# A change to a kernel

A Trainium2 kernel in raw Bass. Each change is traced through the code before it is run; then its result is given, and at the end why.

## The inputs

From the reference program:

~~~python
kernel_name = 'mk_early_fusion_d1_tok_img1024_r4_38bcdd'
~~~

The reference program's inputs, by name, type and shape:

~~~text
x: float32 [64, 3, 84, 84]
txt: float32 [64, 77, 256]
L0_tok_W: float32 [768, 256]
L0_attn_Wq: float32 [256, 256]
L0_attn_Wk: float32 [256, 256]
L0_attn_Wv: float32 [256, 256]
L0_attn_gq: float32 [16]
L0_attn_gk: float32 [16]
L0_attn_Wo: float32 [256, 256]
L0_attn_bo: float32 [256]
L0_attn_ln_w: float32 [256]
L0_attn_ln_b: float32 [256]
L0_ffn_Wg: float32 [256, 8]
L0_ffn_W1: float32 [8, 256, 1024]
L0_ffn_b1: float32 [8, 1024]
L0_ffn_W2: float32 [8, 1024, 256]
L0_ffn_b2: float32 [8, 256]
~~~

## The kernel

This version passes the check below. Parts that the changes do not touch are left out, as marked.

~~~python
from contextlib import ExitStack
import numpy as np
import concourse.bass as bass
from concourse import mybir
F32 = mybir.dt.float32
BF16 = mybir.dt.bfloat16
I32 = mybir.dt.int32
U32 = mybir.dt.uint32
ALU = mybir.AluOpType
ACT = mybir.ActivationFunctionType
AX = mybir.AxisListType
P = 128
B, C_IN, IMG, PATCH = 64, 3, 84, 16
# ... lines 14 to 16 left out
N = N_PATCH + N_TXT
D = 256
KC = D // P
# ... lines 20 to 22 left out
HEADS, HD = 16, 16
THRESH, SHARP = 0.29514, 15.0
LN_EPS, NORM_EPS = 1e-05, 1e-12
E, F = 8, 1024
FC = F // P
CAP = 2 * 2 * TOKENS // E
PAIR = 2
SLOTS = B // PAIR
# ... lines 31 to 36 left out
QKV = 2 * D + D + 2 * HEADS
GATE_AT, OUT_AT, BIASES = 2 * D, 2 * D + 2 * HEADS, 2 * D + 2 * HEADS + D
WCH = 1024
WCHUNKS = 2 * E * KC
TILE, PARTS = 256, 2
FULL, HALVES = 50, 9
TILES = FULL + HALVES
# ... lines 44 to 56 left out
    def settle(self):
        self.eng.wait_ge(self.sem, self.base + self.n)
# ... lines 59 to 80 left out
    for (sem, _), value in zip(waits, values):
# ... lines 82 to 96 left out
        yield steps.mark(nc.vector.scalar_tensor_tensor(out=t, in0=t, scalar=-0.5, in1=x, op0=ALU.mult, op1=ALU.mult))
        last = nc.vector.scalar_tensor_tensor(out=y, in0=t, scalar=1.5, in1=y, op0=ALU.add, op1=ALU.mult)
        yield steps.mark(last) if n < NEWTON_ROUNDS - 1 else last.then_inc(done, 1)
def prepare_and_tokenise(nc, m, dram):
    DEPTH, LOADS = 4, -(-B * N_PATCH // P)
    width = lambda c: min(P, B * N_PATCH - P * c)
    with ExitStack() as ctx:
        sb = lambda n, s, d: ctx.enter_context(nc.sbuf_tensor(n, s, d))
        sem = lambda n: ctx.enter_context(nc.semaphore(n))
# ... lines 106 to 119 left out
        bias = sb("bias", [P, E * D // P], F32)
# ... lines 121 to 127 left out
        ps_tok = [ctx.enter_context(nc.psum_tensor(f"ps_tok{i}", [P, 512], F32)) for i in range(2)]
        ps_bias = ctx.enter_context(nc.psum_tensor("ps_bias", [P, 512], F32))
# ... lines 130 to 155 left out
        def _(sp):
# ... lines 157 to 183 left out
        def _(pool):
# ... lines 185 to 196 left out
        def _(act):
# ... lines 198 to 207 left out
        def _(pe):
            for c in range(LOADS):
# ... lines 210 to 214 left out
                for i, (x, w, f) in enumerate(parts):
                    if c == 0 and f % FIRST == 0:
                        pe.wait_ge(w_tok_ready, f // FIRST + 1)
                    mm = nc.tensor.matmul(ps_tok[c % 2][0:width(c), 0:D], chunk(x, c)[:, width(c) * f:width(c) * (f + 1)], w[:, f, :],
                                          start=i == 0, stop=i == len(parts) - 1)
                mm.then_inc(group_done, 1)
                if c == 6:
                    pe.wait_ge(ln_b_ready, 1)
                    for kc in range(KC):
                        mm = nc.tensor.matmul(ps_bias[:, :], ln_b_cols[:, kc, :], w_raw[:, kc, :], start=kc == 0, stop=kc == KC - 1)
                    mm.then_inc(bias_done, 1)
        @block.vector
        def _(dve):
# ... lines 228 to 230 left out
            def split_biases():
                dve.wait_ge(w_in, 16 * 10)
                dve.wait_ge(consts_in, 16 * 2)
                for i in range(3):
                    rest = bias if i == 0 else bias_rest
                    ins = nc.vector.tensor_copy(bias_parts[:, i], rest[:])
# ... lines 237 to 275 left out
            for half in range(2):
# ... lines 277 to 279 left out
                nc.vector.tensor_tensor(w_tok_lo[:, part], w_tok[:, part], w_tok_hi[:, part], ALU.subtract).then_inc(w_tok_ready, 1)
                if half == 0:
                    dve.wait_ge(hi_ready, 1)
                    nc.vector.tensor_tensor(chunk(pat_lo, 0), chunk(pat, 0), chunk(pat_hi, 0), ALU.subtract).then_inc(lo_ready, 1)
            for c in range(1, LOADS):
# ... lines 285 to 287 left out
                nc.vector.tensor_tensor(chunk(pat_lo, c), chunk(pat, c), chunk(pat_hi, c), ALU.subtract).then_inc(lo_ready, 1)
# ... lines 289 to 301 left out
def plan_tiles(nc, m, st, small, large, planned):
# ... lines 303 to 307 left out
    first, second, count, halves, full, shift_in, rest = [room(E) for _ in range(7)]
    whole_i, pairs_i = [room(E).bitcast(I32) for _ in range(2)]
    before = [room(E * E).rearrange("p (a b) -> p a b", a=E) for _ in range(2)]
    begin, end, v_start, v_left = [[room(E) for _ in range(2)] for _ in range(4)]
    any_, expert, start, left, rows = [room(TILES) for _ in range(5)]
# ... lines 313 to 318 left out
    def assign(i, tiles, size, from_start, from_left):
# ... lines 320 to 323 left out
        st.mark(v.scalar_tensor_tensor(out=v_start[i], in0=begin[i], scalar=float(-size), in1=from_start, op0=ALU.mult, op1=ALU.add))
        st.mark(v.scalar_tensor_tensor(out=v_left[i], in0=begin[i], scalar=float(size), in1=from_left, op0=ALU.mult, op1=ALU.add))
# ... lines 326 to 332 left out
        st.mark(v.scalar_tensor_tensor(out=rows[:, tiles], in0=m.tile_no[:, 0:n], scalar=float(size), in1=any_[:, tiles], op0=ALU.mult, op1=ALU.mult))
# ... lines 334 to 340 left out
        for h in range(PARTS):
            ins = st.mark(v.tensor_tensor(m.valid[:, tiles, h], left[:, tiles], m.pos_p[:, h:h + 1].to_broadcast([P, n]), ALU.is_gt))
# ... lines 343 to 348 left out
        yield st.mark(v.scalar_tensor_tensor(out=halves, in0=full, scalar=-2.0, in1=halves, op0=ALU.mult, op1=ALU.add))
# ... lines 350 to 358 left out
    yield st.mark(v.scalar_tensor_tensor(out=second, in0=second, scalar=0.0, in1=n2, op0=ALU.max, op1=ALU.min))
# ... lines 360 to 377 left out
def fusion_attention(nc, m, dram):
    PROJ, ATT, OUT, ROUTE = 2, 3, 4, 5
# ... lines 380 to 386 left out
    for placed_in, (first, n) in place_in.items():
# ... lines 388 to 391 left out
    cols_of = lambda first, n: slice(PAIR * (first % GROUP), PAIR * (first % GROUP + n))
    with ExitStack() as ctx:
        sb = lambda n, s, d: ctx.enter_context(nc.sbuf_tensor(n, s, d))
        sem = lambda n: ctx.enter_context(nc.semaphore(n))
        pb = lambda n: ctx.enter_context(nc.psum_tensor(n, [P, 512], F32))
        h = sb("h", [P, 2, PAIR, D], F32)
        h_again = sb("h_again", [P, PAIR, D], F32)
        stats = sb("stats", [P, 2, PAIR, 6], F32)
        mv = sb("mv", [P, 2, PAIR, 2], F32)
        squares = sb("squares", [P, NCOLS], F32)
        inv = sb("inv", [P, 2, NCOLS], F32)
        inv_t = sb("inv_t", [P, NCOLS], F32)
        x1 = sb("x1", [P, PAIR, D], F32)
        x2 = sb("x2", [P, PAIR, D], F32)
        qk_sq = sb("qk_sq", [P, PAIR, 2 * D], F32)
        qk4 = qk_sq.rearrange("p g (b c) -> p g b c", b=PAIR)
# ... lines 408 to 414 stand in the diff
        sig = sb("sig", [P, PAIR, 2, 2, KC * 2, N], F32)
        vg = sb("vg", [P, PAIR, D + 2 * HEADS], F32)
# ... lines 417 to 423 stand in the diff
        w_stage = sb("w_stage", [P, 2, WCH], F32)
        logits = sb("logits", [P, GB, E], F32)
        mask1 = sb("mask1", [P, GB, E], F32)
        mask2 = sb("mask2", [P, GB, E], F32)
        ex = sb("ex", [P, GB, E], F32)
        sg = sb("sg", [P, 2, GB, E], F32)
        top = sb("top", [P, GB, 8], F32)
        masks = sb("masks", [P, GB, 2, E], BF16)
        places = sb("places", [P, GB, 2, E], F32)
        entry = sb("entry", [P, GB, 2, 2], F32)
        slot_f = top[:, :, 4:6]
# ... lines 435 to 450 stand in the diff
        q = {n: sem(n) for n in names}
        scattered = [sem(f"scattered{i}") for i in range(len(SIZES))]
        h_loaded = [sem(f"h_loaded{i}") for i in range(2)]
        w_loaded = [sem(f"w_loaded{i}") for i in range(2)]
        out_stored = [sem(f"out_stored{i}") for i in range(2)]
        block = ctx.enter_context(nc.Block())
        late = lambda x, n: x >= n
        def known(s):
# ... lines 459 to 462 left out
        def rows_of_x2(g):
            return x1 if g == LAST else x2
# ... lines 465 to 474 left out
        def _(sp):
# ... lines 476 to 480 left out
            def slot(s, k, ok):
                o = s - OUT
                if ok(0, SLOTS):
                    if late(s, 2):
                        sp.wait_ge(q["w_hi_ready"], s - 1)
                        sp.wait_ge(q["w_lo_ready"], s - 1)
                    sp.dma_start(w_stage[:, s % 2], dram["w_ffn"][bass.ds(s, 1)].rearrange("o p c -> p (o c)")).then_inc(w_loaded[s % 2], 16)
                if ok(OUT, SLOTS):
                    sp.wait_ge(q["h2_ready"], o + 1)
                    sp.dma_start(rows_of(dram["out"], o), h2[0:N, o % 2]).then_inc(out_stored[o % 2], 16)
                if ok(OUT - 1, SLOTS):
                    load(h_again, o + 1, q["h_again_loaded"])
                if ok(OUT + 1, SLOTS):
                    sp.wait_ge(q["x2_ready"], o)
                    sp.dma_start(rows_of(dram["xln"], o - 1), rows_of_x2(o - 1)[0:N]).then_inc(q["xln_stored"], 16)
                if ok(-2, SLOTS):
                    sp.wait_ge(q["x1_ready"], s + 1)
                    load(h[:, s % 2], s + 2, h_loaded[s % 2])
            run(sp, slot)
            for i in range(2):
                sp.wait_ge(out_stored[i], 16 * SLOTS // 2)
            sp.wait_ge(q["xln_stored"], 16 * SLOTS)
# ... lines 503 to 509 left out
        def _(pe):
            def transposes(src, done):
                for b in range(PAIR):
                    for kc in range(KC):
                        mm = nc.tensor.transpose(xT_ps[:, b, kc, :], src[0:N, b, kc * P:(kc + 1) * P], m.ident_f[0:N, 0:N])
                mm.then_inc(done, 1)
            def product(out, at, b, hi, lo, cols, first=True):
                parts = [(x, w, kc) for kc in range(KC) for x, w in ((0, hi), (1, hi), (0, lo))]
                for i, (x, w, kc) in enumerate(parts):
                    mm = nc.tensor.matmul(out, x1T[:, at, b, x, kc, :], w[:, kc, cols], start=first and i == 0, stop=i == len(parts) - 1,
                                          skip_group_check=not first)
                return mm
            def exact(out, lhsT, b, w, cols, first=True):
                for kc in range(KC):
                    mm = nc.tensor.matmul(out, lhsT[:, b, kc, :], w[:, kc, cols], start=first and kc == 0, stop=kc == KC - 1, skip_group_check=not first)
                return mm
            def ranks(first, n):
                nb = PAIR * n
                mk = masks[0:N, cols_of(first, n)].rearrange("n b c e -> n (b c e)")
                add = lambda out, lhs, rhs, start, stop: nc.tensor.matmul(out, lhs, rhs, start=start, stop=stop, skip_group_check=True)
                add(rank_ps(n), m.tri[0:N, :], mk, True, False)
                for back in range(1, nb):
                    add(rank_ps(n)[:, back * W:], m.ones[0:N, :], mk[:, 0:(nb - back) * W], False, back == nb - 1)
                for b in range(nb):
                    mm = add(count_ps(n), m.ones[0:N, :], mk[:, b * W:(b + 1) * W], b == 0, b == nb - 1)
                mm.then_inc(q["pos_done"], n)
            def slot(s, k, ok):
                p, a, o, r = s - PROJ, s - ATT, s - OUT, s - ROUTE
                has_p, has_a, has_o, has_r = ok(PROJ, SLOTS), ok(ATT, SLOTS), ok(OUT, SLOTS), ok(ROUTE, SLOTS)
# ... lines 539 to 579 stand in the diff
                    if b == 0:
                        pe.wait_ge(q["x1T_hi"], p + 1)
                        pe.wait_ge(q["x1T_lo"], p + 1)
                    if late(p, 1):
                        pe.wait_ge(q["qn_ready"], 2 * p + b - 1)
                    if b == 1 and s in place_in:
                        pe.wait_ge(q["pos_read"], sum(place_in[s]))
                    nc.tensor.matmul(bQK[b][0:N, :], m.ones[:, 0:N], m.bias_rows[:, 0:GATE_AT], start=True, stop=False, skip_group_check=True)
                    product(bQK[b][0:N, :], p % 2, b, m.w_hi, m.w_lo, slice(0, 2 * D), first=False).then_inc(q["qk_done"], 1)
                def project_v(b):
                    n = 2 * p + b
                    if late(n, 1):
# ... lines 592 to 611 stand in the diff
                    pe.wait_ge(q["qn_ready"], 2 * min(p, SLOTS))
                    if not has_p:
                        pe.wait_ge(q["pos_read"], first)
# ... lines 615 to 653 stand in the diff
        @block.scalar
        def _(act):
            def slot(s, k, ok):
                p, a, o = s - PROJ, s - ATT, s - OUT
                has_p, has_a, has_o = ok(PROJ, SLOTS), ok(ATT, SLOTS), ok(OUT, SLOTS)
# ... lines 659 to 688 stand in the diff
                        if late(p, 1):
                            act.wait_ge(q["inv_ready"], s)
                    nc.scalar.activation(qk_sq[0:N, b], bQK[b][0:N, :], ACT.Square).then_inc(q["sq_ready"], 1)
                def keep_x2(b):
                    n = o - 1
                    if b == 0:
                        act.wait_ge(q["x2_shift_ready"], n + 1)
                        if n == LAST:
                            act.wait_ge(q["x1T_done"], SLOTS)
                        elif late(n, 1):
                            act.wait_ge(q["xln_stored"], 16 * n)
                            act.wait_ge(q["x2T_done"], n)
                    ins = nc.scalar.activation(rows_of_x2(n)[0:N, b], h2[0:N, n % 2, b], ACT.Identity, bias=x2_shift[0:N, b:b + 1],
# ... lines 702 to 746 stand in the diff
                    act.wait_ge(q["ex_ready"], first + n)
                    nc.scalar.activation(sg[0:N, 0, cols], ex[0:N, cols], ACT.Sigmoid)
                    nc.scalar.activation(sg[0:N, 1, cols], ex[0:N, cols], ACT.Sigmoid, scale=-1.0).then_inc(q["sg_ready"], n)
            act.wait_ge(q["bias_set"], 1)
            run(act, slot)
        @block.gpsimd
        def _(pool):
            nc.gpsimd.memset(sig_bias[:], -THRESH * SHARP).then_inc(q["bias_set"], 1)
            nc.gpsimd.memset(v_pad[:], 0.0).then_inc(q["pad_zero"], 1)
            pool.wait_ge(q["pad_zero"], 1)
            def slot(s, k, ok):
                for c, done in scatter_in[s]:
                    wait_before_dma(pool, (q["pad_zero"], 1), (q["entry_ready"], done))
                    for b in range(PAIR * (c % GROUP), PAIR * (c % GROUP + 1)):
                        for i in range(2):
                            nc.gpsimd.indirect_dma_start(dram["table"], bass.IndirectOffsetOnAxis(ap=slot_i[0:N, b, i:i + 1], axis=0),
# ... lines 763 to 765 left out
        def _(dve):
# ... lines 767 to 782 left out
            def route(first, n):
# ... lines 784 to 791 left out
                yield v.tensor_tensor(X, L, best, ALU.subtract).then_inc(q["ex_ready"], n)
            def read_ranks(first, n):
# ... lines 794 to 796 left out
                v.tensor_tensor(places[0:N, cols_of(first, n)].rearrange("n b c e -> n b (c e)"), rank_ps(n)[0:N, :].rearrange("n (b w) -> n b w", w=W),
                                m.placed[0:N].unsqueeze(1).to_broadcast([N, nb, W]), ALU.add).then_inc(q["pos_read"], n)
            def place(first, n):
# ... lines 800 to 827 left out
                yield v.tensor_tensor(entry[0:N, cols, :, 1], top[0:N, cols, 2:4], col(6).to_broadcast([N, nb, 2]), ALU.mult).then_inc(q["entry_ready"], n)
            def slot(s, k, ok):
                p, a, o, r = s - PROJ, s - ATT, s - OUT, s - ROUTE
                has_p, has_a, has_o, has_r = ok(PROJ, SLOTS), ok(ATT, SLOTS), ok(OUT, SLOTS), ok(ROUTE, SLOTS)
                now, was = inv[0:N, k % 2], inv[0:N, (k + 1) % 2]
                def normalise(b):
                    if late(p, 1):
                        dve.wait_ge(q["qkT_done"], 2 * p + b - 1)
                    v.tensor_tensor(qn[0:N, b].rearrange("n (h d) -> n h d", d=HD), bQK[b][0:N, :].rearrange("n (h d) -> n h d", d=HD),
                                    now[:, NQK + b * 2 * HEADS:NQK + (b + 1) * 2 * HEADS].unsqueeze(2).to_broadcast([N, 2 * HEADS, HD]),
                                    ALU.mult).then_inc(q["qn_ready"], 1)
                def sum_squares(b):
                    dve.wait_ge(q["sq_ready"], 2 * p + b + 1)
                    at = NQK + b * 2 * HEADS
# ... lines 842 to 855 stand in the diff
                    dve.wait_ge(q["v_copied"], 2 * a + 2)
                    st.mark(v.tensor_tensor(gate[0:N], vg[0:N, :, D:], was[:, NQK:NV2].rearrange("n (b h) -> n b h", b=PAIR), ALU.mult))
                if ok(0, SLOTS):
                    dve.wait_ge(h_loaded[s % 2], 32 * (s // 2 + 1))
                    for b in range(PAIR):
                        st.mark(v.bn_stats(stats[0:N, 0, b], h[0:N, s % 2, b]))
                if has_a:
                    st.settle()
                    v.tensor_copy(gate_q[0:N], gate[0:N, :, 0:HEADS].unsqueeze(3).to_broadcast([N, PAIR, HEADS, HD])).then_inc(q["gate_q_ready"], 1)
                    v.tensor_tensor(gate[0:N, :, HEADS:], gate[0:N, :, HEADS:], ln_undo[0:N, a % RING].unsqueeze(2).to_broadcast([N, PAIR, HEADS]),
                                    ALU.mult).then_inc(q["gate_ready"], 1)
                    dve.wait_ge(q["gate_ready"], a + 1)
                    if late(a, 1):
                        dve.wait_ge(q["col_done"], 2 * a)
                    for b in range(PAIR):
                        ins = v.tensor_tensor(
                            v_pad[0:N, b, :, 0:3:2, :], vg[0:N, b, 0:D].rearrange("n (j u d) -> n j u d", u=2, d=HD),
                            gate[0:N, b, HEADS:].rearrange("n (j u) -> n j u", u=2).unsqueeze(3).to_broadcast([N, HALF, 2, HD]), ALU.mult)
                    ins.then_inc(q["vgate_ready"], 1)
                if ok(1, SLOTS):
                    dve.wait_ge(q["w_hi_ready"], s)
                    v.tensor_tensor(m.w_ffn_lo[:, bass.ds(s - 1, 1)].rearrange("p o c -> p (o c)"), w_stage[:, (s - 1) % 2],
# ... lines 878 to 901 stand in the diff
                    for b in range(PAIR):
                        st.mark(v.bn_aggr(mv[0:N, 1, b], stats[0:N, 1, b]))
                st.settle()
                if ok(0, SLOTS):
                    st.mark(v.tensor_scalar(squares[0:N, NV1:NR2], mv[0:N, 0, :, 1], LN_EPS, None, ALU.add))
                if has_o:
                    st.mark(v.tensor_scalar(squares[0:N, NV2:NV1], mv[0:N, 1, :, 1], LN_EPS, None, ALU.add))
                if ok(0, SLOTS):
                    st.settle()
                    st.do(v.reciprocal(squares[0:N, NR2:NCOLS], squares[0:N, NV1:NR2]))
                    st.do(v.tensor_tensor(squares[0:N, NR2:NCOLS], squares[0:N, NR2:NCOLS], mv[0:N, 0, :, 1], ALU.mult))
                    st.mark(v.tensor_scalar(squares[0:N, NR2:NCOLS], squares[0:N, NR2:NCOLS], LN_EPS, None, ALU.add))
                if has_p:
                    sum_squares(1)
                    st.settle()
                    st.mark(v.tensor_scalar(squares[0:N, NQK:NV2], squares[0:N, NQK:NV2], NORM_EPS * NORM_EPS, None, ALU.max))
                chains = []
                if ok(0, SLOTS) or has_p or has_o:
                    chains.append(inverse_sqrt(nc, st, q["inv_ready"], now, squares[0:N], inv_t[0:N]))
                if s in choose_in:
                    dve.wait_ge(q["lg_read"], sum(choose_in[s]))
                    chains.append(route(*choose_in[s]))
                if s in place_in:
                    chains.append(place(*place_in[s]))
                if s == TOTAL - 1:
# ... lines 927 to 934 stand in the diff
                    dve.wait_ge(q["inv_ready"], s + 1)
                if has_o:
                    if late(o, 1):
                        dve.wait_ge(q["x2_ready"], o)
                    v.scalar_tensor_tensor(out=x2_shift[0:N], in0=mv[0:N, 1, :, 0], scalar=-1.0, in1=now[:, NV2:NV1],
                                           op0=ALU.mult, op1=ALU.mult).then_inc(q["x2_shift_ready"], 1)
# ... lines 941 to 961 stand in the diff
            st.settle()
def first_row(eng, m, t, rows):
    return eng.value_load(m.tile_info[0:1, 1, bass.ds(t, 1)], min_val=0, max_val=E * ROWS - rows)
def load_tab(eng, m, dram, start, at, n):
    eng.dma_start(m.tab[:, at, 0:n], dram["table"][bass.ds(start, P * n), :].rearrange("(h p) c -> p h c", p=P)).then_inc(m.tab_in[at], 16)
def expert_tiles(nc, m, dram):
    UP, DOWN = 1, 2
    TOTAL = TILES + DOWN
    LOOP_FROM, UNROLL = 4, 2
    with ExitStack() as ctx:
        sb = lambda n, s, d: ctx.enter_context(nc.sbuf_tensor(n, s, d))
        sem = lambda n: ctx.enter_context(nc.semaphore(n))
        pb = lambda n: ctx.enter_context(nc.psum_tensor(n, [P, 512], F32))
# ... lines 975 to 996 left out
        late = lambda v, n: not isinstance(v, int) or v >= n
# ... lines 998 to 1012 left out
        def _(sp):
# ... lines 1014 to 1023 left out
        def _(pool):
# ... lines 1025 to 1030 left out
            def slot(s, k, ok):
                d = s - DOWN
                if ok(0, TILES):
                    wait_before_dma(pool, (q["b2_in"], 16), (q["ids_ready"], s + 1), *([(q["turned"], s - 1)] if late(s, 2) else []))
# ... lines 1035 to 1042 left out
        def _(pe):
            pe.wait_ge(q["b2_in"], 16)
            def slot(s, k, ok):
# ... lines 1046 to 1048 left out
                if ok(UP, TILES):
# ... lines 1050 to 1053 left out
                    for c in range(KC):
                        for h in range(row_parts(u)):
                            mm = nc.tensor.transpose(x_ps[:, c, h * P:(h + 1) * P], x[:, (k - UP) % 2, h, c * P:(c + 1) * P], m.ident_f)
                    mm.then_inc(q["turned"], 1)
                if ok(DOWN, TILES):
# ... lines 1059 to 1061 left out
                    for h in range(row_parts(d)):
                        rows = slice(h * P, (h + 1) * P)
                        out = bY[at][:, h * D:(h + 1) * D]
                        nc.tensor.matmul(out, m.ones[:], b2_rows[:, bass.ds(e_down, 1), :].rearrange("p o d -> p (o d)"), start=True, stop=False)
                        for f in range(FC):
                            if h == 0 and f % 2 == 0:
                                pe.wait_ge(q["act_ready"], (FC // 2) * d + f // 2 + 1)
                            for a, w in ((act_hi, m.w_ffn_hi), (act_lo, m.w_ffn_hi), (act_hi, m.w_ffn_lo)):
                                rhs = w[:, bass.ds(2 * e_down + (2 * E + f // 4), 1), (f % 4) * D:(f % 4 + 1) * D].rearrange("p o d -> p (o d)")
                                mm = nc.tensor.matmul(out, a[:, at, f, rows], rhs, start=False, stop=f == FC - 1 and w is m.w_ffn_lo)
                    mm.then_inc(q["down_done"], 1)
                if ok(UP, TILES):
# ... lines 1074 to 1076 left out
                    for b in range(FC // 2):
                        if late(u, 1):
                            pe.wait_ge(q["gelu_ready"], (FC // 2) * (u - 1) + b + 1)
                        for f in range(2):
                            parts = [(p, w, kc) for kc in range(KC) for p, w in ((0, m.w_ffn_hi), (1, m.w_ffn_hi), (0, m.w_ffn_lo))]
                            for i, (p, w, kc) in enumerate(parts):
                                lhs = w[:, bass.ds(2 * e_up + kc, 1), (2 * b + f) * P:(2 * b + f + 1) * P].rearrange("p o d -> p (o d)")
                                mm = nc.tensor.matmul(bH[b][:, f * TILE:f * TILE + P * row_parts(u)], lhs, xT[:, at, p, kc, 0:P * row_parts(u)],
                                                      start=i == 0, stop=i == len(parts) - 1)
                        mm.then_inc(q["up_done"], 1)
            run(pe, None, slot)
        @block.scalar
        def _(act):
            def slot(s, k, ok):
                u = s - UP
                if ok(UP, TILES):
# ... lines 1093 to 1099 left out
                    for b in range(FC // 2):
# ... lines 1101 to 1103 left out
                        for f in range(2):
                            ins = nc.scalar.activation(act_f[:, 2 * b + f, cols], bH[b][:, f * TILE:f * TILE + P * row_parts(u)], ACT.Gelu,
                                                       bias=m.b1[:, bass.ds(e * FC + (2 * b + f), 1)])
# ... lines 1107 to 1109 left out
        def _(dve):
# ... lines 1111 to 1148 left out
            def weigh(d, at):
                dve.wait_ge(q["down_done"], d + 1)
                for h in range(row_parts(d)):
                    ins = v.tensor_scalar(y[:, at, h], bY[at][:, h * D:(h + 1) * D], weight[:, at, h:h + 1], None, ALU.mult)
# ... lines 1153 to 1180 left out
        sb = lambda n, s, d: ctx.enter_context(nc.sbuf_tensor(n, s, d))
        self.w_ffn_hi = sb("w_ffn_hi", [P, WCHUNKS, WCH], BF16)
        self.w_ffn_lo = sb("w_ffn_lo", [P, WCHUNKS, WCH], BF16)
        self.w_hi = sb("w_hi", [P, KC, QKV], BF16)
        self.w_lo = sb("w_lo", [P, KC, QKV], BF16)
        self.w_out = sb("w_out", [P, KC, D], F32)
        self.w_gate = sb("w_gate", [P, KC, E], F32)
        self.bias_rows = sb("bias_rows", [P, BIASES], BF16)
        self.b1 = sb("b1", [P, E * FC], F32)
        self.tri = sb("tri", [P, P], BF16)
        self.ones = sb("ones", [P, P], BF16)
# ... lines 1192 to 1203 left out
        self.ident_f, self.tri_f, self.rev_e, self.index_e = at["ident_f"], at["tri_f"], at["rev_e"], at["index_e"]
        self.sign, self.centre, self.centre_e = at["sign"], at["centre"], at["centre_e"]
        self.first_tokens, self.pos_p, self.away = at["first_tokens"], at["pos_p"], at["away"]
        self.below, self.tile_no, self.odd = at["below"], at["tile_no"], at["odd"]
def build(nc, dram):
    dram = dict(dram)
    dram["tok"] = nc.dram_tensor("tok_rows", [B * N_PATCH, D], F32, kind="Internal").ap()
    dram["bias_parts"] = nc.dram_tensor("bias_part_rows", [3, E * D], BF16, kind="Internal").ap()
# ... lines 1212 to 1218 left out
def kernel(**inputs):
# ... lines 1220 to 1225 left out
    rows = lambda w: w.reshape(KC, P, -1).transpose(1, 0, 2)
# ... lines 1227 to 1253 left out
~~~

## The check

Each version is built for the chip and then run in the instruction-level simulator with its race detector on. The run must end, and the outputs must be finite and agree with the reference within bounds. A version can fail by a data race, a semaphore race, a deadlock, NaN or inf, wrong values, a read of memory that it has not written, or a refusal by the build. The simulator fills memory that was never written with NaN and refuses most reads of bytes that still belong to an earlier tile. The race detector takes semaphore waits and drains, with what follows from them, as order. Queue order serves between TensorE's matmuls and transposes, except in the row-tile case below; on another engine it does not order a compute instruction's write after an earlier compute instruction's read, whatever the distance. It also counts as data races, when nothing orders them, two engines on one PSUM bank and 32-partition quadrant, reads included; two matmuls from different row tiles of one tiling mode into one bank and quadrant; and two Pool instructions in which different Q7 cores both read or both write the same 16 partitions, the cores being counted from each operand's start partition. A wait on an engine's compute instruction covers its earlier compute instructions. Most reads of SBUF or PSUM bytes last written under another tensor's name are refused, padding included.

## Change 1, to the kernel above

~~~diff
--- before.py
+++ after.py
@@ -408,7 +408,7 @@
         x1T = sb("x1T", [P, 2, PAIR, 2, KC, N], BF16)
         qn = sb("qn", [P, PAIR, 2 * D], F32)
         qkT = sb("qkT", [P, PAIR, 2 * KC, N], F32)
-        odd_qT = sb("odd_qT", [P, PAIR, KC, N], F32)
+        odd_qT = sb("odd_qT", [P, KC, N], F32)
         ln_scale = sb("ln_scale", [P, PAIR], F32)
         ln_undo = sb("ln_undo", [P, RING, PAIR], F32)
         x2_shift = sb("x2_shift", [P, PAIR], F32)
@@ -417,7 +417,7 @@
         gate = sb("gate", [P, PAIR, 2 * HEADS], F32)
         gate_q = sb("gate_q", [P, PAIR, HEADS, HD], F32)
         v_pad = sb("v_pad", [P, PAIR, HALF, 3, HD], F32)
-        cg = sb("cg", [P, KC, N], F32)
+        cg = sb("cg", [P, PAIR, KC, N], F32)
         cT = sb("cT", [P, PAIR, KC, N], F32)
         h2 = sb("h2", [P, 2, PAIR, D], F32)
         x2T = sb("x2T", [P, PAIR, KC, N], F32)
@@ -435,16 +435,16 @@
         slot_i = sb("slot_i", [P, GB, 2], U32)
         sums = sb("sums", [P, 2 * E], F32)
         sig_bias = sb("sig_bias", [P, 1], F32)
-        bT, bQK0, bQK1, bV, bKT, bC = [pb(n) for n in ("bT", "bQK0", "bQK1", "bV", "bKT", "bC")]
-        bS = ctx.enter_context(nc.psum_tensor("bS", [P, 2, 512], F32))
+        bT, bQK0, bQK1, bVC = [pb(n) for n in ("bT", "bQK0", "bQK1", "bVC")]
+        bS = ctx.enter_context(nc.psum_tensor("bS", [P, 4, 512], F32))
         bQK = [bQK0, bQK1]
         xT_ps = bT[:, 0:PAIR * KC * N].rearrange("p (b k n) -> p b k n", b=PAIR, k=KC)
-        qkT_ps = bKT[:, 0:2 * KC * N].rearrange("p (c n) -> p c n", c=2 * KC)
+        qkT_ps = bT[:, 0:2 * KC * N].rearrange("p (c n) -> p c n", c=2 * KC)
         lg_ps = bT[:, 4 * N:4 * N + PAIR * E]
         W = 2 * E
         rank_ps, count_ps = lambda n: bQK1[:, 0:PAIR * n * W], lambda n: bQK1[:, GB * W:(GB + 1) * W]
-        names = """x1_ready x1T_done x1T_hi x1T_lo qk_done v_done v_copied sq_ready inv_ready
-            qn_ready qkT_done qkT_ready score_done sig_ready gate_ready gate_q_ready x2_shift_ready vgate_ready
+        names = """x1_shift_ready x1_ready x1T_done x1T_hi x1T_lo qk_done v_done v_copied sq_ready inv_ready
+            qn_ready qkT_done qkT_ready score_done sig_ready gate_ready gate_q_ready gates_done x2_shift_ready vgate_ready
             col_done cg_ready c_ready wo_done h2_ready x2_ready xln_stored x2T_done x2T_ready lg_done
             lg_read masks_ready pos_done pos_read entry_ready w_hi_ready w_lo_ready dve_steps2
             pad_zero bias_set ex_ready sg_ready h_again_loaded planned""".split()
@@ -539,41 +539,52 @@
                 def turn(b):
                     n = 2 * a + b
                     pe.wait_ge(q["qn_ready"], n + 1)
-                    if late(n, 1):
+                    if b == 0:
+                        pe.wait_ge(q["x1T_lo"], min(s - 1, SLOTS))
+                        if ok(ROUTE + 1, SLOTS):
+                            pe.wait_ge(q["lg_read"], r)
+                    else:
                         pe.wait_ge(q["qkT_ready"], n)
                     for c in range(2 * KC):
                         mm = nc.tensor.transpose(qkT_ps[:, c, :], qn[0:N, b, c * P:(c + 1) * P], m.ident_f[0:N, 0:N])
                     mm.then_inc(q["qkT_done"], 1)
-                def scores(pair, b, half):
+                def scores(pair, b):
                     n = 2 * pair + b
                     pe.wait_ge(q["qkT_ready"], n + 1)
-                    if late(n, 1) or half:
-                        pe.wait_ge(q["sig_ready"], 2 * n + half)
+                    if late(n, 1):
+                        pe.wait_ge(q["sig_ready"], 2 * n)
                     for c in range(KC):
                         for odd in range(2):
-                            for u in range(2):
-                                first = 2 * HD * (2 * half + u)
-                                rows = slice(first, first + HD * (1 + odd))
-                                mm = nc.tensor.matmul(bS[0:N, u, (2 * c + odd) * N:(2 * c + odd + 1) * N], qkT[rows, b, KC + c, :],
-                                                      (odd_qT if odd else qkT)[rows, b, c, :], start=True, stop=True)
+                            for g in range(4):
+                                rows = slice(2 * HD * g, 2 * HD * g + HD * (1 + odd))
+                                mm = nc.tensor.matmul(bS[0:N, g, (2 * c + odd) * N:(2 * c + odd + 1) * N], qkT[rows, b, KC + c, :],
+                                                      odd_qT[rows, c, :] if odd else qkT[rows, b, c, :], start=True, stop=True)
                                 if c == KC - 1 and odd:
                                     mm.then_inc(q["score_done"], 1)
+                def expand_gates():
+                    pe.wait_ge(q["gate_q_ready"], a + 1)
+                    pe.wait_ge(q["x1T_lo"], min(s, SLOTS))
+                    pe.wait_ge(q["qkT_ready"], 2 * a + 2)
+                    for b in range(PAIR):
+                        for kc in range(KC):
+                            mm = nc.tensor.matmul(xT_ps[:, b, kc, :], gate_q[0:N, b].rearrange("n h d -> n (h d)")[:, kc * P:(kc + 1) * P],
+                                                  m.ident_f[0:N, 0:N], start=True, stop=True, skip_group_check=True)
+                    mm.then_inc(q["gates_done"], 1)
                 def collapse(pair, b):
                     n = 2 * pair + b
                     if b == 0:
-                        pe.wait_ge(q["gate_q_ready"], pair + 1)
-                    if late(n, 1):
+                        pe.wait_ge(q["vgate_ready"], pair + 1)
+                        if has_p:
+                            pe.wait_ge(q["v_copied"], 2 * p + 2)
+                        elif has_o:
+                            pe.wait_ge(q["h2_ready"], o + 1)
+                    else:
                         pe.wait_ge(q["c_ready"], n)
-                    for kc in range(KC):
-                        mm = nc.tensor.matmul(bC[:, (2 + kc) * N:(3 + kc) * N], gate_q[0:N, b].rearrange("n h d -> n (h d)")[:, kc * P:(kc + 1) * P],
-                                              m.ident_f[0:N, 0:N], start=True, stop=True, skip_group_check=True)
-                    if b == 0:
-                        pe.wait_ge(q["vgate_ready"], pair + 1)
                     pe.wait_ge(q["sig_ready"], 2 * n + 2)
                     for c in range(KC):
                         for odd in range(2):
                             for j in range(4):
-                                mm = nc.tensor.matmul(bC[32 * j:32 * j + 32, c * N:(c + 1) * N], v_pad[0:N, b, 4 * c + j, odd:odd + 2, :].rearrange("n x d -> n (x d)"),
+                                mm = nc.tensor.matmul(bVC[32 * j:32 * j + 32, c * N:(c + 1) * N], v_pad[0:N, b, 4 * c + j, odd:odd + 2, :].rearrange("n x d -> n (x d)"),
                                                       sig[0:N, b, j // 2, j % 2, 2 * c + odd, :], start=odd == 0, stop=odd == 1, skip_group_check=True)
                     mm.then_inc(q["col_done"], 1)
                 def project_qk(b):
@@ -592,20 +603,16 @@
                         pe.wait_ge(q["v_copied"], n)
                     if b == 0 and has_o:
                         pe.wait_ge(q["h2_ready"], o + 1)
-                    product(bV[0:N, 0:D + 2 * HEADS], p % 2, b, m.w_hi, m.w_lo, slice(2 * D, QKV))
-                    nc.tensor.matmul(bV[0:N, D:D + 2 * HEADS], m.ones[:, 0:N], m.bias_rows[:, GATE_AT:OUT_AT], start=False, stop=True,
+                    product(bVC[0:N, 0:D + 2 * HEADS], p % 2, b, m.w_hi, m.w_lo, slice(2 * D, QKV))
+                    nc.tensor.matmul(bVC[0:N, D:D + 2 * HEADS], m.ones[:, 0:N], m.bias_rows[:, GATE_AT:OUT_AT], start=False, stop=True,
                                      skip_group_check=True).then_inc(q["v_done"], 1)
                 if has_a:
                     turn(0)
                 if has_p:
                     project_qk(0)
-                if ok(1, SLOTS):
-                    pe.wait_ge(q["x1_ready"], s)
-                    if ok(ROUTE + 1, SLOTS):
-                        pe.wait_ge(q["lg_read"], r)
-                    transposes(x1, q["x1T_done"])
                 if has_a:
-                    scores(a, 0, 0)
+                    turn(1)
+                    scores(a, 0)
                 if s in place_in:
                     first, n = place_in[s]
                     pe.wait_ge(q["masks_ready"], first + n)
@@ -615,39 +622,44 @@
                     ranks(first, n)
                 if has_o:
                     pe.wait_ge(q["v_copied"], 2 * min(p, SLOTS))
-                    if late(o, 1) and not has_p:
-                        pe.wait_ge(q["h2_ready"], o)
-                    nc.tensor.matmul(bV[0:N, :], m.ones[:, 0:N], m.bias_rows[:, OUT_AT:BIASES].unsqueeze(1).to_broadcast([P, PAIR, D]), start=True, stop=False,
+                    pe.wait_ge(q["c_ready"], 2 * o + 2)
+                    nc.tensor.matmul(bVC[0:N, :], m.ones[:, 0:N], m.bias_rows[:, OUT_AT:BIASES].unsqueeze(1).to_broadcast([P, PAIR, D]), start=True, stop=False,
                                      skip_group_check=True)
-                    pe.wait_ge(q["c_ready"], 2 * o + 2)
                     for b in range(PAIR):
-                        mm = exact(bV[0:N, b * D:(b + 1) * D], cT, b, m.w_out, slice(0, D), first=False)
+                        mm = exact(bVC[0:N, b * D:(b + 1) * D], cT, b, m.w_out, slice(0, D), first=False)
                     mm.then_inc(q["wo_done"], 1)
-                if has_a:
-                    scores(a, 0, 1)
+                if ok(1, SLOTS):
+                    pe.wait_ge(q["x1_ready"], s)
+                    if has_a:
+                        pe.wait_ge(q["qkT_ready"], 2 * a + 2)
+                    elif late(s, 2):
+                        pe.wait_ge(q["x1T_lo"], s - 1)
+                    transposes(x1, q["x1T_done"])
                 if has_p:
                     project_qk(1)
+                    project_v(0)
                 if has_a:
-                    turn(1)
-                    collapse(a, 0)
-                    scores(a, 1, 0)
+                    scores(a, 1)
+                    expand_gates()
+                if has_p:
+                    project_v(1)
                 if has_r:
                     pe.wait_ge(q["x2_ready"], r + 1)
                     pe.wait_ge(q["x1T_lo"], min(s, SLOTS))
+                    if has_a:
+                        pe.wait_ge(q["cg_ready"], a + 1)
+                    elif late(r, 1):
+                        pe.wait_ge(q["lg_read"], r)
+                    transposes(rows_of_x2(r), q["x2T_done"])
+                if has_a:
+                    collapse(a, 0)
+                if has_r:
+                    pe.wait_ge(q["x2T_ready"], r + 1)
                     if late(r, 1):
                         pe.wait_ge(q["lg_read"], r)
-                    transposes(rows_of_x2(r), q["x2T_done"])
-                if has_p:
-                    project_v(0)
-                if has_a:
-                    scores(a, 1, 1)
-                if has_r:
-                    pe.wait_ge(q["x2T_ready"], r + 1)
                     for b in range(PAIR):
                         mm = exact(lg_ps[0:N, b * E:(b + 1) * E], x2T, b, m.w_gate, slice(0, E))
                     mm.then_inc(q["lg_done"], 1)
-                if has_p:
-                    project_v(1)
                 if has_a:
                     collapse(a, 1)
             run(pe, slot)
@@ -659,30 +671,37 @@
                 def keep_turned(b):
                     n = 2 * a + b
                     act.wait_ge(q["qkT_done"], n + 1)
-                    if late(n, 2):
-                        act.wait_ge(q["score_done"], 4 * n - 4)
+                    if late(n, 1):
+                        act.wait_ge(q["score_done"], 4 * n)
                     nc.scalar.copy(qkT[:, b], qkT_ps)
-                    nc.scalar.activation(odd_qT[:, b], qkT_ps[:, 0:KC], ACT.Copy, scale=m.odd).then_inc(q["qkT_ready"], 1)
+                    nc.scalar.activation(odd_qT[:], qkT_ps[:, 0:KC], ACT.Copy, scale=m.odd).then_inc(q["qkT_ready"], 1)
                 def keep_v(b):
                     n = 2 * p + b
                     act.wait_ge(q["v_done"], n + 1)
                     if late(p, 1) and b == 0:
                         act.wait_ge(q["vgate_ready"], p)
-                    nc.scalar.copy(vg[0:N, b], bV[0:N, 0:D + 2 * HEADS]).then_inc(q["v_copied"], 1)
+                    nc.scalar.copy(vg[0:N, b], bVC[0:N, 0:D + 2 * HEADS]).then_inc(q["v_copied"], 1)
                 def resonance(pair, b, half):
                     n = 2 * pair + b
-                    for u in range(2):
-                        act.wait_ge(q["score_done"], 4 * n + 2 * half + u + 1)
+                    act.wait_ge(q["score_done"], 4 * n + 4)
                     if late(n, 2) and half == 0:
                         act.wait_ge(q["col_done"], n - 1)
-                    nc.scalar.activation(sig[0:N, b, half].rearrange("n u j t -> n u (j t)"), bS[0:N, :, 0:4 * N], ACT.Sigmoid,
+                    nc.scalar.activation(sig[0:N, b, half].rearrange("n u j t -> n u (j t)"), bS[0:N, 2 * half:2 * half + 2, 0:4 * N], ACT.Sigmoid,
                                          bias=sig_bias[0:N, :], scale=SHARP).then_inc(q["sig_ready"], 1)
-                def keep_gates(pair, b):
-                    n = 2 * pair + b
-                    act.wait_ge(q["col_done"], n + 1)
-                    if late(n, 1):
-                        act.wait_ge(q["c_ready"], n)
-                    nc.scalar.copy(cg[:], bC[:, 2 * N:4 * N].rearrange("p (k n) -> p k n", n=N)).then_inc(q["cg_ready"], 1)
+                def keep_gates():
+                    act.wait_ge(q["gates_done"], a + 1)
+                    if late(a, 1):
+                        act.wait_ge(q["c_ready"], 2 * a)
+                    nc.scalar.copy(cg[:], xT_ps).then_inc(q["cg_ready"], 1)
+                def keep_x1(b):
+                    n = s - 1
+                    if b == 0:
+                        act.wait_ge(q["x1_shift_ready"], n + 1)
+                        if late(n, 1):
+                            act.wait_ge(q["x1T_done"], n)
+                    ins = nc.scalar.activation(x1[0:N, b], h[0:N, n % 2, b], ACT.Identity, bias=mv[0:N, 0, b, 0:1], scale=ln_scale[0:N, b:b + 1])
+                    if b == PAIR - 1:
+                        ins.then_inc(q["x1_ready"], 1)
                 def squares_of(b):
                     act.wait_ge(q["qk_done"], 2 * p + b + 1)
                     if b == 0:
@@ -702,45 +721,45 @@
                                                scale=inv[0:N, (k + 1) % 2, NV2 + b:NV2 + b + 1])
                     if b == PAIR - 1:
                         ins.then_inc(q["x2_ready"], 1)
-                if has_o:
-                    keep_gates(o, 1)
                 if has_a:
                     keep_turned(0)
+                if ok(1, SLOTS):
+                    keep_x1(0)
                 if has_p:
                     squares_of(0)
+                if ok(1, SLOTS):
+                    keep_x1(1)
+                if has_a:
+                    keep_turned(1)
+                    resonance(a, 0, 0)
+                    resonance(a, 0, 1)
                 if ok(1, SLOTS):
                     act.wait_ge(q["x1T_done"], s)
                     if late(s, 3):
                         act.wait_ge(q["v_done"], 2 * (s - 1) - 2)
                     nc.scalar.copy(x1T[:, (s - 1) % 2, :, 0], xT_ps).then_inc(q["x1T_hi"], 1)
-                if has_a:
-                    resonance(a, 0, 0)
                 if ok(OUT + 1, SLOTS):
                     keep_x2(0)
                     keep_x2(1)
-                if ok(0, SLOTS):
-                    act.wait_ge(w_loaded[s % 2], 16 * (s // 2 + 1))
-                    nc.scalar.copy(m.w_ffn_hi[:, bass.ds(s, 1)].rearrange("p o c -> p (o c)"), w_stage[:, s % 2]).then_inc(q["w_hi_ready"], 1)
-                if has_a:
-                    resonance(a, 0, 1)
                 if has_p:
                     squares_of(1)
+                    keep_v(0)
                 if has_a:
-                    keep_turned(1)
-                    keep_gates(a, 0)
                     resonance(a, 1, 0)
+                    keep_gates()
+                if has_p:
+                    keep_v(1)
                 if ok(ROUTE, SLOTS):
                     r = s - ROUTE
                     act.wait_ge(q["x2T_done"], r + 1)
                     if late(r, 1):
                         act.wait_ge(q["lg_done"], r)
                     nc.scalar.copy(x2T[:], xT_ps).then_inc(q["x2T_ready"], 1)
-                if has_p:
-                    keep_v(0)
                 if has_a:
                     resonance(a, 1, 1)
-                if has_p:
-                    keep_v(1)
+                if ok(0, SLOTS):
+                    act.wait_ge(w_loaded[s % 2], 16 * (s // 2 + 1))
+                    nc.scalar.copy(m.w_ffn_hi[:, bass.ds(s, 1)].rearrange("p o c -> p (o c)"), w_stage[:, s % 2]).then_inc(q["w_hi_ready"], 1)
                 if s in choose_in:
                     first, n = choose_in[s]
                     cols = cols_of(first, n)
@@ -842,14 +861,11 @@
                     st.mark(v.tensor_reduce(squares[0:N, at:at + 2 * HEADS], qk_sq[0:N, b].rearrange("n (h d) -> n h d", d=HD), AX.X, ALU.add))
                 def gate_collapse(pair, b):
                     n = 2 * pair + b
-                    dve.wait_ge(q["cg_ready"], n + 1)
+                    dve.wait_ge(q["col_done"], n + 1)
+                    dve.wait_ge(q["cg_ready"], pair + 1)
                     if b == 0 and late(pair, 1):
                         dve.wait_ge(q["wo_done"], pair)
-                    v.tensor_tensor(cT[:, b], bC[:, 0:2 * N].rearrange("p (k n) -> p k n", n=N), cg[:], ALU.mult).then_inc(q["c_ready"], 1)
-                def first_context():
-                    for _ in range(5):
-                        yield True
-                    gate_collapse(a, 0)
+                    v.tensor_tensor(cT[:, b], bVC[:, 0:2 * N].rearrange("p (k n) -> p k n", n=N), cg[:, b], ALU.mult).then_inc(q["c_ready"], 1)
                 if has_o:
                     gate_collapse(o, 1)
                 if has_a:
@@ -878,24 +894,26 @@
                                     m.w_ffn_hi[:, bass.ds(s - 1, 1)].rearrange("p o c -> p (o c)"), ALU.subtract).then_inc(q["w_lo_ready"], 1)
                 if s in place_in:
                     read_ranks(*place_in[s])
-                if ok(1, SLOTS):
-                    dve.wait_ge(q["x1T_hi"], s)
-                    v.tensor_tensor(x1T[:, (s - 1) % 2, :, 1], xT_ps, x1T[:, (s - 1) % 2, :, 0], ALU.subtract).then_inc(q["x1T_lo"], 1)
+                if has_p:
+                    sum_squares(0)
                 if has_o:
                     dve.wait_ge(q["wo_done"], o + 1)
                     dve.wait_ge(q["h_again_loaded"], 32 * (o + 1))
                     if late(o, 2):
                         dve.wait_ge(q["x2_ready"], o - 1)
                         dve.wait_ge(out_stored[o % 2], 16 * (o // 2))
-                    v.tensor_tensor(h2[0:N, o % 2], bV[0:N, :].rearrange("n (b d) -> n b d", b=PAIR), h_again[0:N],
+                    v.tensor_tensor(h2[0:N, o % 2], bVC[0:N, :].rearrange("n (b d) -> n b d", b=PAIR), h_again[0:N],
                                     ALU.add).then_inc(q["h2_ready"], 1)
                     dve.wait_ge(q["h2_ready"], o + 1)
                     for b in range(PAIR):
                         st.mark(v.bn_stats(stats[0:N, 1, b], h2[0:N, o % 2, b]))
-                if has_p:
-                    sum_squares(0)
+                if ok(1, SLOTS):
+                    dve.wait_ge(q["x1T_hi"], s)
+                    v.tensor_tensor(x1T[:, (s - 1) % 2, :, 1], xT_ps, x1T[:, (s - 1) % 2, :, 0], ALU.subtract).then_inc(q["x1T_lo"], 1)
                 st.settle()
                 if ok(0, SLOTS):
+                    if late(s, 1):
+                        dve.wait_ge(q["x1_ready"], s)
                     for b in range(PAIR):
                         st.mark(v.bn_aggr(mv[0:N, 0, b], stats[0:N, 0, b]))
                 if has_o:
@@ -927,8 +945,6 @@
                     dve.wait_ge(q["qkT_done"], 2 * SLOTS)
                     chains.append(plan_tiles(nc, m, st, qn[:].rearrange("p b c -> p (b c)"),
                                              [t[:, g].rearrange("p b c -> p (b c)") for t in (qk4, h) for g in range(2)], q["planned"]))
-                if has_a:
-                    chains.append(first_context())
                 st.settle()
                 in_turn(st, *chains)
                 if ok(0, SLOTS) or has_p or has_o:
@@ -941,21 +957,20 @@
                 if ok(0, SLOTS):
                     st.mark(v.tensor_tensor(ln_undo[0:N, s % RING], now[:, NR2:NCOLS], squares[0:N, NR2:NCOLS], ALU.mult))
                     st.mark(v.tensor_tensor(ln_scale[0:N], now[:, NV1:NR2], now[:, NR2:NCOLS], ALU.mult))
+                if ok(0, SLOTS):
+                    st.settle()
+                    v.scalar_tensor_tensor(out=mv[0:N, 0, :, 0], in0=mv[0:N, 0, :, 0], scalar=-1.0, in1=ln_scale[0:N],
+                                           op0=ALU.mult, op1=ALU.mult).then_inc(q["x1_shift_ready"], 1)
                 if has_p:
                     normalise(0)
+                if has_a:
+                    gate_collapse(a, 0)
                 if has_r:
                     if s in choose_in:
                         dve.wait_ge(q["ex_ready"], sum(choose_in[s]))
                     dve.wait_ge(q["lg_done"], r + 1)
                     at = slice(PAIR * ((k - ROUTE) % RING), PAIR * ((k - ROUTE) % RING + 1))
                     v.tensor_copy(logits[0:N, at], lg_ps[0:N, :].rearrange("n (b e) -> n b e", e=E)).then_inc(q["lg_read"], 1)
-                if ok(0, SLOTS):
-                    st.settle()
-                    if late(s, 1):
-                        dve.wait_ge(q["x1T_done"], s)
-                    for b in range(PAIR):
-                        ins = v.tensor_scalar(x1[0:N, b], h[0:N, s % 2, b], mv[0:N, 0, b, 0:1], ln_scale[0:N, b:b + 1], ALU.subtract, ALU.mult)
-                    ins.then_inc(q["x1_ready"], 1)
                 if has_p:
                     normalise(1)
             run(dve, slot)
~~~

### Trace

1. Hunks in order.
 - `odd_qT` loses its PAIR axis; `cg` gains one.
 - PSUM: bV, bKT and bC go, bVC comes, `bS` grows to 4 banks, and `qkT_ps` moves into bT. New semaphores are `x1_shift_ready` and `gates_done`.
 - PE: new waits in `turn`; `scores` is whole instead of halved; `expand_gates` writes bT; `collapse`, `project_v` and the output product share bVC; the slot is reordered.
 - Scalar: `keep_turned`, `resonance` and `keep_gates` change, `keep_x1` is new, and the order changes, with `w_hi` now after `resonance(a, 1, 1)`.
 - Vector: `gate_collapse` waits change, `first_context` is gone, `sum_squares(0)` and h2 precede x1T_lo, `mv` is guarded by `x1_ready`, and the shift replaces the x1 computation.

2. Space. PSUM held 6+2 banks and now holds 4+4 = 8, which is the whole memory. SBUF: one tensor loses KC*N floats and the other gains the same. Two more semaphores are small growth against the 256 on the core, of which some are reserved.

3. Scores. Group g starts at partition 32g and writes `bS[0:N, g, ...]`, so each row tile keeps its own bank. The increments are 4 per n, on the last c and odd. For n=0 `resonance` waits 4, for n=1 it waits 8. Scores n waits `sig_ready` 2n, which both halves of n-1 supply. The next increments cannot come before the waiting reads finish. The column ranges are separate, and a `start` clears bits, not data. Closed.

4. Is the shared `odd_qT` overwritten early? `keep_turned` for n waits `score_done` 4n: for n=1 that is 4, so scores(0,0) has finished. PE issues turn(1) then scores(a,0), and the latter needs only `qkT_ready` 2a+1, so keep_turned(1) is not in a cycle with it. Closed.

5. bT at turn(0). It waits `x1T_lo` s-1, and `lg_read` r once s >= 6. At s=4, with no routing in slot 3, the last bT user is expand_gates(0), read by `keep_gates`. Does anything order that read? `qn_ready` 3 does not: normalise(0) precedes gate_collapse(0,0). But PE's collapse(0,1) waited `c_ready` 1, and Vector waited `cg_ready` 1 before that increment. The read is ordered. At s=5 the same chain runs through `c_ready` 3. At s=6 `lg_read` 1 covers slot 5's logits. The last turn is at s=34.

6. Rest of bT in a slot.
 - turn(1) waits `qkT_ready` 2a+1.
 - The x1 transposes wait 2a+2; at s=2 they wait `x1T_lo` 1, and s=1 is first.
 - `expand_gates` waits `x1T_lo` min(s,32) and `qkT_ready` 2a+2.
 - The x2 transposes wait `cg_ready` a+1, or `lg_read` r at s=35 and 36.
 - The logits wait `x2T_ready`.
 - Vector's x1T_lo read follows `x1T_hi`; the Scalar engine's next bT read needs a PE write that waited `x1T_lo`. So no two readers meet in the bank, which the Trainium skill (PSUM) counts as a collision even between reads.

7. bVC. The output product waits `v_copied` 2*min(p,32) and `c_ready` 2o+2, so collapse(o,1) has been read. project_v(0) waits `h2_ready` o+1. At s=3 has_o is false, but no collapse has happened before it and `v_copied` 2 holds. project_v(1) waits `v_copied` 2p+1. collapse(a,0) waits 2p+2, or `h2_ready` 32-style counts at s=34 (o=30, value 31). collapse(a,1) waits `c_ready` 2a+1. At s=35 the product waits `c_ready` 64.
 Do the accumulate bits survive? Each group begins with `start=True` and closes before the next begins in its quadrant. Clearing by a later c leaves finished data, as the Trainium skill's PSUM page says only bits are cleared. The gate bias adds onto columns that the product has just written. Closed.

8. `cg` and `gate_q`. `keep_gates` copies [P,2,KC,N] into the same shape and waits `c_ready` 2a, so both earlier reads are finished. `gate_collapse` waits `col_done` n+1 and `cg_ready` pair+1, and reads `cg[:, b]`. `gate_q` is rewritten after gate_collapse(o,1) waited `col_done` 2o+2, which follows expand_gates on PE. cT[:,0] waits `wo_done`; cT[:,1] comes a slot later, after that same wait.

9. x1 path. Vector settles, then writes -mean*ln_scale over the mean. Is the mean needed afterwards? Variance went into `squares` earlier, and `ln_undo` uses `squares` and `now`. `keep_x1` gives h*scale + bias, equal to (h-mean)*scale. `bn_aggr` at slot s waits `x1_ready` s, which follows the Scalar reads of mv and ln_scale; the rewrite of ln_scale is later still. x1 itself is guarded by `x1T_done` n. h is reloaded after `x1_ready` s+1, with Vector's bn_stats covered through `x1_shift_ready`. h is reused by `plan_tiles` in the last slot; Vector waited `x1T_hi` 32, issued after the last keep_x1.

10. Other buffers. x1T[(s-1)%2] was last read by pair s-3, and `v_done` 2s-4 covers its project_v(1), the last product. At slot 35 inv[k%2] is rewritten after keep_x2 of slot 34; `cg_ready` 32 from slot 34 follows that read on the Scalar engine. In other tail slots sum_squares(1) or the same wait covers it. sig is guarded by `col_done` n-1, vg by `vgate_ready` p.

11. Deadlock, middle slot.
 - Scalar: keep_turned(0), keep_x1(0), squares(0), keep_x1(1), keep_turned(1) and resonance(0) need turn, qk0 and scores(a,0), all before PE's first need of current Vector work (apart from ranks, with masks from earlier work as far as printed).
 - Vector: c_ready, the gates, ranks read and squares come before `wo_done`; PE's product needs only `c_ready`. h2 precedes x1T_lo, and x1T_lo needs only x1T_hi.
 - PE: transposes(x1) needs `x1_ready` and `qkT_ready`, both issued earlier by Scalar. project_v(0) needs h2, done before x1T_lo. expand_gates needs x1T_lo. project_v(1) needs keep_v(0).
 - Scalar then runs resonance(1,0), keep_gates, keep_v(1), and the x2T copy, whose transposes need `cg_ready`. collapse(a,0) needs keep_v(1), earlier. gate_collapse(a,0) precedes Vector's wait on `lg_done`, while PE's logits come before collapse(a,1), so neither waits on the other.

12. Does the SP queue close a cycle now that `x1_ready` s+1 arrives in Scalar's slot s+1? SP holds at the end of its slot s. keep_x1 in slot s+1 needs only the Vector shift of slot s, whose h was loaded in SP slot s-2. `w_loaded` for slot s was issued before the hold, and h for s+1 in SP slot s-1. h_again and the xln store of slot s also precede the hold. No cycle.

13. Weighing. No fault found in the printed lines. The riskiest new access is turn(0) in bT at slots 4 and 5, closed by collapse's `c_ready` wait behind `cg_ready`. Residual risk lies in the left-out wait lines and in rounding of x1 near routing ties. The forecast is a pass.

Verdict before the run: it passes the check (chance of passing: 84 in 100).

### Result

The version passed the check. It also gave the right result on a Trainium2 chip.

## Why change 1 passed

A near version failed with a data race:

~~~text
PsumBankConflict: PSUM bank conflict (core 0): PE WRITE(bT) and the earlier DVE READ(bT) both use PSUM bank 0, partitions 0-31, and nothing orders them: the earlier instruction is DVE instruction #1761 and engine PE is only synchronized with DVE instructions through #1760.
Prior Instruction I-11489 : DVE TensorCopy wait:S[lg_done]>=31 out=[dt.float32@logits_set+32:[[64, 102], [1, 16]]] in=[dt.float32@bT_set+408:[[512, 102], [1, 16]]]  update:S[lg_read]++1
[cut]
~~~

From that version to this one:

~~~diff
--- before.py
+++ after.py
@@ -649,4 +649,6 @@
                     if has_a:
                         pe.wait_ge(q["cg_ready"], a + 1)
+                    elif late(r, 1):
+                        pe.wait_ge(q["lg_read"], r)
                     transposes(rows_of_x2(r), q["x2T_done"])
                 if has_a:
~~~

The weak place is the shared bank bT in the last slot that has routing work. At s=36, r=31, neither attention nor output work remains, so PE reaches `transposes(rows_of_x2(r), q["x2T_done"])` with, in its routing branch, only the waits `x2_ready` 32 and `x1T_lo` 32.

`x2_ready` 32 comes from Scalar after `x2_shift_ready` 32. Vector makes that increment in slot 35, before it copies that slot's logits out of bT. That copy waits `lg_done` 31 and raises `lg_read` to 31, so nothing orders it before the transposes.

The near version's message shows this: the reader is the copy with `wait:S[lg_done]>=31`, and PE is synchronized only through #1760, one instruction short of #1761. PE's next `lg_read` wait stands after the transposes.

The added `elif late(r, 1): pe.wait_ge(q["lg_read"], r)` demands 31 before the write. At s=35 the output product's wait on `c_ready` 64 already follows slot 34's logits copy. In slots with attention, `turn(0)` waits `lg_read` r from s=6, and `cg_ready` a+1 orders the gates' read.

The deciding rule, that two engines may not use one bank and quadrant at the same time, is in the message and in the Trainium skill's PSUM page.

The trace in hindsight. The forecast was right. Step 6 decided it: it names `lg_read` r at s=35 and 36, though it neither names the logits copy nor tests s=36, where the wait is indispensable.

Step 11 is false in "PE's product needs only `c_ready`": it also waits `v_copied` 2*min(p, 32), met by the previous slot's copies, so no cycle follows. Step 4 is false in the same way where scores(a,0) "needs only `qkT_ready` 2a+1": from a=1 it also waits `sig_ready` 4a, met by the previous slot's `resonance` calls. So is step 12 where `keep_x1` in slot s+1 "needs only the Vector shift of slot s": from s=1 it also waits `x1T_done` s, which PE raises in slot s. Neither closes a cycle.

Step 13 calls turn(0) at slots 4 and 5 the riskiest access. Its chain holds, but the near failure lies at the last x2 transposes.

The pass settles the doubts about left-out waits and x1 rounding for this check's inputs. Step 11 took the masks from unprinted lines.

To carry over. When several PSUM tensors are merged into one bank, trace the last slots, where the stages whose waits ordered the bank have ended, and check that each PE write still waits for the last Vector or Scalar read of it.
